# A change to a kernel

A Trainium2 kernel in raw Bass. Each change is traced through the code before it is run; then its result is given, and at the end why.

## The inputs

From the reference program:

~~~python
kernel_name = 'mk_gnn_resnorm_d2_gnn_r64_6d0bc6'
~~~

The reference program's inputs, by name, type and shape:

~~~text
x: float32 [100000, 64]
src: int32 [25000]
dst: int32 [25000]
edge_attr_32: float32 [25000, 32]
edge_weight: float32 [25000]
edge_weight_n2: float32 [25000]
L0_gnn_W: float32 [64, 64]
L0_gnn_b: float32 [64]
L0_gnn_deg_coeff: float32 [2]
L0_gnn_coeff_param: float32 [3]
L0_gnn_scale_param: float32 [1]
L1_gnn_We1: float32 [64, 160]
L1_gnn_be1: float32 [64]
L1_gnn_We2: float32 [64, 64]
L1_gnn_be2: float32 [64]
L1_gnn_Wn1: float32 [64, 128]
L1_gnn_bn1: float32 [64]
L1_gnn_Wn2: float32 [64, 64]
L1_gnn_bn2: float32 [64]
~~~

## The kernel

This version passes the check below. Parts that the changes do not touch are left out, as marked.

~~~python
import concourse.bass as bass
from concourse import mybir
from contextlib import ExitStack
F32 = mybir.dt.float32
I32 = mybir.dt.int32
BF16 = mybir.dt.bfloat16
ALU = mybir.AluOpType
ACT = mybir.ActivationFunctionType
AXX = mybir.AxisListType.X
class Chain:
    def __init__(self, eng, sem):
        self.eng, self.sem, self.n, self.passed = eng, sem, 0, 0
    def mark(self, ins):
        ins.then_inc(self.sem, 1)
        self.n += 1
        return self.n
    def need(self, n):
        self.eng.wait_ge(self.sem, self.passed + n)
        self.eng.nop(nofuse=True)
    def step(self, ins):
        self.need(self.mark(ins))
def wait(eng, sem, value):
    if isinstance(value, int) and value <= 0:
        return
    eng.wait_ge(sem, value)
    eng.nop(nofuse=True)
LAG, B_LAG = 5, 9
A_STEPS, B_STEPS = 62, 48
def over_groups(eng, groups, body, chain=None, per_pass=0, step=2, lag=LAG):
    passes = (groups - lag) // step
    assert lag + step * passes == groups and step % 2 == 0
    for i in range(lag):
        body(i, i % step, i // 2)
    n = chain.n if chain else 0
    with eng.Fori(0, passes) as k:
        if chain:
            chain.passed = k * per_pass
        for r in range(lag, lag + step):
            body(k * step + r, r % step, k * (step // 2) + r // 2)
    if chain:
        assert chain.n - n == per_pass, chain.n - n
        chain.n, chain.passed = n + passes * per_pass, 0
    for i in range(groups, groups + lag):
        body(i, i % step, i // 2)
def gnn(nc, x, src, dst, edge_attr, edge_w, edge_w2, W, b, deg_coeff, coeff_param, scale_param,
        We1, be1, We2, be2, Wn1, bn1, Wn2, bn2, out):
    N, F = x.shape
    E, EF = edge_attr.shape
    P = 128
    T = -(-E // P)
    G = 4
    GROUPS = T // G
    assert T == GROUPS * G
    FULL = E // T
    REST = E - FULL * T
    assert FULL == P - 1
    R = 8
    CH = P * R
    CHUNKS = 2 * GROUPS
    B_STEP = -(-(N - CH - GROUPS * CH) // (GROUPS - 1))
    B0 = N - CH - (GROUPS - 1) * B_STEP
    assert B0 <= GROUPS * CH and B_STEP <= CH
    EPS_LN, EPS_SIM = 1e-5, 1e-8
    SPLIT, LOW = 65023.5, 255.5
    PAD_KEY = N + P - 1
    SKIP = 1 << 20
    C = 2 * P
    assert P * C >= T * P and T < C and T * P <= 1 << 15 and PAD_KEY < 2 * 65024
    FILLER = float(2.0 ** 127)
    META = EF + 2
    ZR = -(-(N + 2 * P) // (GROUPS * P)) * P
    sums = nc.dram_tensor("prop_sums", [GROUPS * ZR, F], F32, kind="Internal").ap()
    prop = nc.dram_tensor("prop_sorted", [T * P, F], F32, kind="Internal").ap()
    meta = nc.dram_tensor("edge_rows", [T * P, META], F32, kind="Internal").ap()
    ctx = ExitStack()
    with ctx:
        def sb(name, shape, dt=F32):
            return ctx.enter_context(nc.sbuf_tensor(name, shape, dt))
        def ps(name):
            return ctx.enter_context(nc.psum_tensor(name, [P, 512], F32))
        def sem(name):
            return ctx.enter_context(nc.semaphore(name))
        ident = sb("ident", [P, P])
        lane = sb("lane", [P, 1], I32)
        edge_no = sb("edge_no", [P, T], I32)
        bits = sb("bits", [P, 7], I32)
        signs = sb("signs", [P, 7])
        turn = sb("turn", [P, 8])
        wt = sb("wt", [P, 9, P])
        w2x = sb("w2x", [P, F])
        wmean = sb("wmean", [P, 1])
        w2c = sb("w2c", [P, F])
        w2z = sb("w2z", [P, F])
        wh_w = sb("wh_w", [P, P])
        wc_w = sb("wc_w", [P, F])
        z_w = sb("z_w", [P, P])
        n2_w = sb("n2_w", [P, P])
        n2x = sb("n2x", [P, F])
        brow = sb("brow", [P, F])
        brow_c = sb("brow_c", [P, F])
        zrow = sb("zrow", [P, F])
        bn2_row = sb("bn2_row", [P, F])
        bn2_c = sb("bn2_c", [P, F])
        PARTS = (0, 32, 64)
        ROW_Z, ROW_N2, ROW_WH, ROW_C = range(4)
        ones_b = sb("ones_b", [65, P], BF16)
        rows8 = sb("rows8", [65, 4, R, F], BF16)
        part_b = sb("part_b", [P, 4, F], BF16)
        part = sb("part", [P, 4, F])
        left = sb("left", [P, 4, F])
        rmean = sb("rmean", [P, 3])
        be1_col = sb("be1_col", [P, 1])
        be2_col = sb("be2_col", [F, 1])
        bn1_col = sb("bn1_col", [P, 1])
        par = sb("par", [P, 6])
        par_work = sb("par_work", [P, 8])
        warm = sb("warm", [1, 1])
        cs = sb("cs", [P, 3])
        src_i = sb("src_i", [P, T], I32)
        dst_i = sb("dst_i", [P, T], I32)
        key = sb("key", [P, T + 1])
        key_next = sb("key_next", [P, T])
        key_prev = sb("key_prev", [P, T])
        more_too = sb("more", [P, G + T])
        more = more_too[:, G:G + T]
        link = sb("link", [P, T])
        last = sb("last", [P, T])
        src_at = sb("src_at", [P, T], I32)
        edge_at = sb("edge_at", [P, T], I32)
        sum_at = sb("sum_at", [P, T], I32)
        out_at = sb("out_at", [P, T], I32)
        edge = sb("edge", [P, T, META])
        y_all = sb("y_all", [P, T, 2 * F])
        y_flat = y_all[:, :, :].rearrange("p t f -> p (t f)")
        stage = y_all[:, 0:9, :]
        AT = 9 * 2 * F
        edge_st = y_flat[:, AT:AT + T * META].rearrange("p (t w) -> p t w", w=META)
        AT += T * META
        ef_st = y_flat[:, AT:AT + T * EF]
        AT += T * EF
        ZW = ZR // P * F
        zero = y_flat[:, AT:AT + ZW]
        ZERO_TILE = AT // (2 * F)
        AT += ZW
        order = [y_flat[:, AT + C * k:AT + C * (k + 1)] for k in range(2)]
# ... lines 146 to 163 left out
        run = [sb(f"run{q}", [F, G * P]) for q in range(2)]
        sm = [sb(f"sm{q}", [P, G, F]) for q in range(2)]
        carry = sb("carry", [F, 2])
        NE = 3 * G
# ... lines 168 to 208 left out
        a_link = sem("a_link"); a_msg = sem("a_msg"); a_msg_ps = sem("a_msg_ps"); a_links = sem("a_links")
        a_run = sem("a_run"); a_sum_ps = sem("a_sum_ps"); a_sum = sem("a_sum")
        a_acc = [sem("a_acc0"), sem("a_acc1")]; a_lin = [sem("a_lin0"), sem("a_lin1")]; a_chain = sem("a_chain")
        b_pl = [sem("b_pl0"), sem("b_pl1")]; b_pg = [sem("b_pg0"), sem("b_pg1")]
        b_more = sem("b_more"); b_pl_ps = sem("b_pl_ps"); b_mores = sem("b_mores"); b_run = sem("b_run")
# ... lines 214 to 217 left out
        b_o_ps = sem("b_o_ps"); b_sqo = sem("b_sqo"); b_out = sem("b_out")
        b_sct = [sem("b_sct0"), sem("b_sct1")]; b_chain = sem("b_chain")
        def live(i):
            return not isinstance(i, int) or 0 <= i < GROUPS
        def alive(d):
            return not isinstance(d, int) or 0 <= d < CHUNKS
        def least(a, b):
            return min(a, b) if isinstance(a, int) else a
        def grp(i):
            return bass.ds(i * G, G)
        def back(i):
            return bass.ds(i * -G + (GROUPS - 1) * G, G)
        PIECES = ((0, FULL // 16 * 16, T), (FULL // 16 * 16, FULL, T), (FULL, P, REST))
        def load_edges(eng, to, of, done, w=1):
            for lo, hi, n in PIECES:
                of_rows = of[lo * T:lo * T + (hi - lo) * n]
                if w == 1:
                    of_rows = of_rows.rearrange("(p t) -> p t", t=n)
                else:
                    of_rows = of_rows.rearrange("(p t) f -> p (t f)", t=n)
                eng.dma_start(to[lo:hi, 0:n * w], of_rows).then_inc(done, 16)
        def row(a, n=P):
            return a.rearrange("(a f) -> a f", a=1).to_broadcast([n, a.shape[0]])
        def chunk(a, r0):
            return a[bass.ds(r0, CH), :].rearrange("(p r) f -> p (r f)", r=R)
        def chunk_no(i, half, lag):
            return i * 2 + (half - lag)
        def chunk_row(i, half, lag):
            odd = (half - lag) % 2
            k = i + (half - lag - odd) // 2
            return k * B_STEP + B0 if odd else k * CH
        def flipped(a):
            n = a.shape[-1]
            assert a.ap[-1][0] == 1
            return bass.AP(a.tensor, a.offset + (n - 1), list(a.ap[:-1]) + [[-1, n]])
        N_ROWS, N_WEIGHT = 9, 14
        block = ctx.enter_context(nc.Block())
        @block.sync
        def _(sp):
            zeroed = []
            def zero_sums(pieces):
                for _ in range(min(pieces, GROUPS - len(zeroed))):
                    c = len(zeroed)
                    sp.dma_start(sums[c * ZR:(c + 1) * ZR, :].rearrange("(p r) f -> p (r f)", p=P), zero)\
                        .then_inc(sums_zero, 16)
                    zeroed.append(c)
            sp.wait_ge(src_pad, 1)
            load_edges(sp, src_i, src, src_in)
            sp.wait_ge(pads_set, 1)
            for a, t in ((dst, dst_i[:, :]), (edge_w, ew), (edge_w2, ew2)):
                load_edges(sp, t, a, edges_in)
            sp.dma_start(par[:, 0:3], row(coeff_param)).then_inc(params_in, 16)
            sp.dma_start(par[:, 3:4], row(scale_param)).then_inc(params_in, 16)
            sp.dma_start(par[:, 4:6], row(deg_coeff)).then_inc(params_in, 16)
            sp.wait_ge(zero_set, 2)
            load_edges(sp, ef_st, edge_attr, ef_in, EF)
            rows = [(w2x[0:F, :], W), (w2x[F:P, :], W),
                    (brow[:, :], row(b)), (bn2_row[:, :], row(bn2)),
                    (be1_col[0:F, :], be1.rearrange("(f a) -> f a", a=1)),
                    (be1_col[F:P, :], be1.rearrange("(f a) -> f a", a=1)),
                    (be2_col[:, :], be2.rearrange("(f a) -> f a", a=1)),
                    (bn1_col[0:F, :], bn1.rearrange("(f a) -> f a", a=1)),
                    (bn1_col[F:P, :], bn1.rearrange("(f a) -> f a", a=1))]
            assert len(rows) == N_ROWS
            for to, of in rows:
                sp.dma_start(to, of).then_inc(rows_in, 16)
            loads = [(stage[0:F, 0, 0:F], We1[:, F:P]), (stage[0:F, 0, F:P], We1[:, 0:F])]
            loads += [(stage[0:F, 1 + j, EF * j:EF * (j + 1)], We1[:, P:P + EF]) for j in range(G)]
            loads += [(stage[0:F, 5, 0:F], We2), (stage[0:F, 6, 0:F], Wn1[:, F:P]), (stage[0:F, 6, F:P], Wn1[:, 0:F]),
                      (stage[0:F, 7, 0:F], Wn1[:, 0:F]), (stage[F:P, 7, F:P], Wn1[:, 0:F]),
                      (stage[0:F, 8, 0:F], Wn2), (stage[F:P, 8, F:P], Wn2)]
            loads += [(stage[F:P, 5, 0:F], We2)]
            assert len(loads) == N_WEIGHT
            for to, of in loads:
                sp.dma_start(to, of).then_inc(weights_in, 16)
            sp.wait_ge(zero_set, 3)
            zero_sums(GROUPS)
            def body_a(i, q, h):
                for half in range(2):
                    d = chunk_no(i, half, 0)
                    if alive(d):
                        wait(sp, xd_t, d)
                        sp.dma_start(xd[:, :], chunk(x, chunk_row(i, half, 0))).then_inc(xd_in, 16)
                if live(i - 2):
                    wait(sp, a_sum, i - 2 + 1)
                    sp.dma_start(prop[bass.ds((i - 2) * (G * P), G * P), :].rearrange("(g p) f -> p g f", p=P),
                                 sm[q][:, :, :]).then_inc(a_lin[q], 16)
            def body_b(i, r, h):
                q = r % 2
                if live(i):
                    wait(sp, b_pl_ps, i - 1)
                    sp.dma_start(pl[q][:, :, 0:F],
                                 prop[bass.ds(i * -(G * P) + (GROUPS - 1) * (G * P), G * P), :]
                                 .rearrange("(g p) f -> p g f", p=P)).then_inc(b_pl[q], 16)
            over_groups(sp, GROUPS, body_a)
            sp.wait_ge(a_lin[0], 16 * ((GROUPS + 1) // 2))
            sp.wait_ge(a_lin[1], 16 * (GROUPS // 2))
            sp.wait_ge(xdt_set, CHUNKS)
            sp.wait_ge(zd_ps, CHUNKS)
            over_groups(sp, GROUPS, body_b, step=4, lag=B_LAG)
            sp.wait_ge(od_out, 16 * CHUNKS)
        @block.gpsimd
        def _(pool):
            ch = Chain(pool, pool_chain)
            nc.gpsimd.iota(edge_no[:, :], pattern=[[1, T]], base=0, channel_multiplier=T)
            nc.gpsimd.iota(lane[:, :], pattern=[[0, 1]], base=0, channel_multiplier=1).then_inc(consts_set, 1)
            pool.wait_ge(consts_set, 1)
            ch.step(nc.gpsimd.memset(dst_i[96:P, :], 0))
            ch.step(nc.gpsimd.memset(ew[96:P, :], 0.0))
            nc.gpsimd.memset(ew2[96:P, :], 0.0).then_inc(pads_set, 1)
            pool.wait_ge(pads_set, 1)
            ch.step(nc.gpsimd.memset(ident[:, :], 0.0))
            nc.gpsimd.affine_select(out=ident[:, :], in_=ident[:, :], compare_op=ALU.not_equal, fill=1.0,
                                    base=0, pattern=[[-1, P]], channel_multiplier=1).then_inc(consts_set, 1)
            pool.wait_ge(consts_set, 2)
            nc.gpsimd.memset(stage, 0.0).then_inc(zero_set, 1)
            pool.wait_ge(zero_set, 1)
            nc.gpsimd.memset(ef_st[96:P, REST * EF:T * EF], 0.0).then_inc(zero_set, 1)
            pool.wait_ge(zero_set, 2)
            nc.gpsimd.memset(zero, 0.0).then_inc(zero_set, 1)
            def gather(to, table, index, done):
                nc.gpsimd.indirect_dma_start(to, None, table, bass.IndirectOffsetOnAxis(ap=index, axis=0))\
                    .then_inc(done, 16)
            def scatter(table, index, of, done):
                nc.gpsimd.indirect_dma_start(table, bass.IndirectOffsetOnAxis(ap=index, axis=0), of, None,
                                             bounds_check=N - 1, oob_is_err=False).then_inc(done, 16)
            def tiles(i):
                return range(i * G, (i + 1) * G)
            def dst_at(t):
                return edge[:, t, EF + 1:EF + 2].bitcast(I32)
            def edges(i):
                for t in tiles(i):
                    gather(edge[:, t, :], meta, edge_at[:, t:t + 1], a_edge[i % 2])
            pool.wait_ge(at_set, 1)
            pool.wait_ge(meta_out, 16)
            edges(0)
            edges(1)
            for i in range(GROUPS + 3):
                q = i % 2
                if i < GROUPS:
                    wait(pool, a_edge[q], (i // 2 + 1) * (16 * G))
                    wait(pool, a_xt_ps, i - 1)
                    for j, t in enumerate(tiles(i)):
                        gather(xg[q][:, j, F:2 * F], x, src_at[:, t:t + 1], a_xg[q])
                        gather(xg[q][:, j, 0:F], x, dst_at(t), a_xg[q])
                if i + 2 < GROUPS:
                    edges(i + 2)
                if i == 2:
                    pool.wait_ge(sums_zero, 16 * GROUPS)
                    pool.wait_ge(flags_set, 1)
                if i >= 3:
                    wait(pool, a_sum, i - 3 + 1)
                    for j, t in enumerate(tiles(i - 3)):
                        scatter(sums, sum_at[:, t:t + 1], sm[1 - q][:, j, :], a_acc[1 - q])
            pool.wait_ge(a_acc[0], 16 * G * ((GROUPS + 1) // 2))
            pool.wait_ge(a_acc[1], 16 * G * (GROUPS // 2))
            for i in range(GROUPS + 5):
                q = i % 2
                if i < GROUPS:
                    wait(pool, b_v, i - 1)
                    for j, t in enumerate(tiles(GROUPS - 1 - i)):
                        gather(xg[q][:, j, 0:F], sums, dst_at(t), b_pg[q])
                if i == 2:
                    pool.wait_ge(od_out, 16 * CHUNKS)
                if i >= 5:
                    wait(pool, b_out, i - 5 + 1)
                    for j, t in enumerate(tiles(GROUPS - 1 - (i - 5))):
                        scatter(out, out_at[:, t:t + 1], sm[1 - q][:, j, :], b_sct[1 - q])
            pool.wait_ge(b_sct[0], 16 * G * ((GROUPS + 1) // 2))
            pool.wait_ge(b_sct[1], 16 * G * (GROUPS // 2))
        @block.tensor
        def _(pe):
            mm, tr = nc.tensor.matmul, nc.tensor.transpose
            pe.wait_ge(consts_set, 2)
            for n in range(2 * 8 + 1):
                pe.wait_ge(order_set, 2 * n + 2)
                tr(p_d[:, 0:P], order[0][:, 0:P], ident[:, :])
                tr(p_d[:, P:C], order[0][:, P:C], ident[:, :]).then_inc(order_ps, 1)
                if n == 9:
                    pe.wait_ge(weights_in, 16 * N_WEIGHT)
                    for k in range(9):
                        w_last = tr((p_w, p_z, p_s)[k // 4][:, (k % 4) * P:(k % 4 + 1) * P], stage[:, k, :],
                                    ident[:, :])
                    w_last.then_inc(wt_ps, 1)
            pe.wait_ge(weights_set, 1)
            pe.wait_ge(wt_set, 1)
            pe.wait_ge(order_read, 1)
            def rows_in_psum(p, kind, n):
                mm(p[:, 0:n * F], ones_b[:, :], rows8[:, kind, 0:n, :].rearrange("a r f -> a (r f)"),
                   start=True, stop=False)
            def with_row(p, left, right, kind):
                rows_in_psum(p, kind, R)
                for k in range(4):
                    s = slice(k * P, (k + 1) * P)
                    last_mm = mm(p[:, s], left[:, s], right, start=False, stop=k == 3)
                return last_mm
            def dense_in(i, half):
                d = chunk_no(i, half, 0)
                if alive(d):
                    wait(pe, xd_in, d * 16 + 16)
                    wait(pe, xdt_set, d)
                    for k in range(4):
                        last_mm = tr(p_d[:, k * P:(k + 1) * P], xd[:, k * P:(k + 1) * P], ident[:, :])
                    last_mm.then_inc(xd_t, 1)
            def dense_z(i, half):
                d = chunk_no(i, half, 1)
                if alive(d):
                    wait(pe, xdt_set, d + 1)
                    wait(pe, x1d_set, d)
                    with_row(p_e, xdt, z_w[:, :], ROW_Z).then_inc(zd_ps, 1)
            def dense_t(i, half):
                d = chunk_no(i, half, 3)
                if alive(d):
                    wait(pe, x1d_set, d + 1)
                    wait(pe, x1t_set, d)
                    of = x1d[(half - 3) % 2]
                    for k in range(4):
                        last_mm = tr(p_x[:, k * P:(k + 1) * P], of[:, k * P:(k + 1) * P], ident[:, :])
                    last_mm.then_inc(x1d_t, 1)
            def dense_h(i, half):
                d = chunk_no(i, half, 3)
                if alive(d):
                    wait(pe, x1t_set, d + 1)
                    wait(pe, hd_set, d)
                    mm(p_t[:, :], wt[:, 7, :], x1t[:, :], start=True, stop=True).then_inc(hd_ps, 1)
            def dense_o(i, half):
                d = chunk_no(i, half, 3)
                if alive(d):
                    wait(pe, hd_set, d + 1)
                    wait(pe, vd_set, d)
                    with_row(p_o, hd, n2_w[:, :], ROW_N2).then_inc(od_ps, 1)
            def body_a(i, q, h):
                if live(i):
                    wait(pe, a_xg[q], (h + 1) * (32 * G))
                    wait(pe, a_xt, i)
                    wait(pe, hd_set, chunk_no(i, 1, 4))
                    for j in range(G):
                        last_mm = tr(p_t[:, j * P:(j + 1) * P], xg[q][:, j, :], ident[:, :])
                    last_mm.then_inc(a_xt_ps, 1)
                if alive(chunk_no(i, 0, 3)):
                    wait(pe, a_run, least(i - 1, GROUPS))
                    wait(pe, a_links, least(i - 1, GROUPS))
                dense_t(i, 0)
                dense_in(i, 0)
                if alive(chunk_no(i, 0, 3)):
                    wait(pe, a_xt, least(i + 1, GROUPS))
                dense_h(i, 0)
                if live(i):
                    wait(pe, a_xt, i + 1)
                    wait(pe, a_dot, i * G)
                    wait(pe, a_y, i)
                    wait(pe, a_whc, i)
                    wait(pe, a_sum, i - 2)
                    rows_in_psum(p_w, ROW_WH, R)
                    for j in range(G):
                        mm(p_w[:, j * P:(j + 1) * P], xt[0][:, j * P:(j + 1) * P], wh_w[:, :], start=False,
                           stop=j == G - 1)
                    rows_in_psum(p_s, ROW_C, G)
                    for j in range(G):
                        last_mm = mm(p_s[:, j * F:(j + 1) * F], xt[0][:, j * P:(j + 1) * P], wc_w[:, :], start=False,
                                     stop=j == G - 1)
                    last_mm.then_inc(a_wh_ps, 1)
                    with_row(p_z, xt[0], z_w[:, :], ROW_Z).then_inc(a_wh_ps, 1)
                if isinstance(i, int) and i == 0:
                    pe.wait_ge(weights_set, 2)
                dense_z(i, 0)
                dense_o(i, 0)
                dense_t(i, 1)
                dense_in(i, 1)
                if alive(chunk_no(i, 1, 3)):
                    wait(pe, a_xt, least(i + 1, GROUPS))
                dense_h(i, 1)
                if live(i - 2):
                    wait(pe, a_run, i - 2 + 1)
                    wait(pe, a_whc, least(i + 1, GROUPS))
                    for j in range(G):
                        last_mm = tr(p_s[:, (G + j) * F:(G + j + 1) * F], run[q][:, j * P:(j + 1) * P],
                                     ident[0:F, 0:F])
                    last_mm.then_inc(a_sum_ps, 1)
                if live(i - 1):
                    wait(pe, a_msg, i - 1 + 1)
                    wait(pe, a_link, i - 1 + 1)
                    if alive(chunk_no(i, 1, 3)):
                        wait(pe, x1t_set, chunk_no(i, 1, 3) + 1)
                    for j in range(G):
                        last_mm = tr(p_x[:, j * P:(j + 1) * P], msgl[:, j, :], ident[:, :])
                    last_mm.then_inc(a_msg_ps, 1)
                dense_z(i, 1)
                dense_o(i, 1)
            def body_b(i, r, h):
                q = r % 2
                if live(i):
                    wait(pe, b_pl[q], (h + 1) * 16)
                    wait(pe, b_more, i + 1)
                    wait(pe, b_mores, i)
                    wait(pe, b_run, i)
                    for j in range(G):
                        last_mm = tr(p_x[:, j * P:(j + 1) * P], pl[q][:, j, :], ident[:, :])
                    last_mm.then_inc(b_pl_ps, 1)
                if live(i - 2):
                    wait(pe, b_xt, i - 2 + 1)
                    wait(pe, b_eft, i - 2 + 1)
                    wait(pe, b_h, i - 2)
                    mm(p_w[:, :], wt[:, 0, :], xt[q][:, :], start=True, stop=False)
                    for j in range(G):
                        last_mm = mm(p_w[:, j * P:(j + 1) * P], wt[:, 1 + j, :], eft, start=False, stop=j == G - 1)
                    last_mm.then_inc(b_h_ps, 1)
                if live(i - 3):
                    wait(pe, b_agg, i - 3 + 1)
                    wait(pe, b_n, i - 3)
                    mm(p_e[:, :], wt[:, 6, :], xt[1 - q][:, :], start=True, stop=True).then_inc(b_n_ps, 1)
                if live(i):
                    wait(pe, b_run, i + 1)
                    wait(pe, b_v, i)
                    for j in range(G):
                        last_mm = tr(p_s[:, j * F:(j + 1) * F], run[q][:, j * P:(j + 1) * P], ident[0:F, 0:F])
                    last_mm.then_inc(b_sum_ps, 1)
                if live(i - 1):
                    wait(pe, b_x1, i)
                    wait(pe, b_xt, i - 1)
                    for j in range(G):
                        last_mm = tr(p_t[:, j * P:(j + 1) * P], x1e[:, j, :], ident[:, :])
                    last_mm.then_inc(b_xt_ps, 1)
                    wait(pe, b_ef, i)
                    wait(pe, b_eft, i - 1)
                    tr(p_d[:, 0:P], efg, ident[:, :]).then_inc(b_ef_ps, 1)
                if live(i - 3):
                    wait(pe, b_n, i - 3 + 1)
                    wait(pe, b_out, i - 3)
                    rows_in_psum(p_o, ROW_N2, G)
                    for j in range(G):
                        last_mm = mm(p_o[:, j * F:(j + 1) * F], xt[1 - q][:, j * P:(j + 1) * P], n2x[:, :], start=False,
                                     stop=j == G - 1)
                    last_mm.then_inc(b_o_ps, 1)
                if live(i - 2):
                    wait(pe, b_h, i - 2 + 1)
                    wait(pe, b_m, i - 2)
                    mm(p_z[:, :], wt[:, 5, :], ht, start=True, stop=True).then_inc(b_m_ps, 1)
# ... lines 556 to 558 left out
        def _(act):
            A = nc.scalar.activation
# ... lines 561 to 581 left out
            for lo, hi, _ in PIECES[0:2]:
                act.dma_start(key_next[lo:hi, :], key[lo + 1:hi + 1, 0:T]).then_inc(shifts_in, 16)
                act.dma_start(key_prev[lo + 1:hi + 1, :], key[lo:hi, 0:T]).then_inc(shifts_in, 16)
            act.dma_start(key_next[P - 1:P, :], key[0:1, 1:T + 1]).then_inc(shifts_in, 16)
            act.dma_start(key_prev[0:1, 1:T], key[P - 1:P, 0:T - 1]).then_inc(shifts_in, 16)
            def dense_xt(i, half):
                d = chunk_no(i, half, 0)
                if alive(d):
                    wait(act, xd_t, d + 1)
                    wait(act, zd_ps, d)
                    nc.scalar.copy(xdt[:, :], p_d[:, :]).then_inc(xdt_set, 1)
            def dense_sq(i, half):
                d = chunk_no(i, half, 1)
                if alive(d):
                    wait(act, zd_ps, d + 1)
                    wait(act, var1_set, d)
                    A(sqd[:, :], p_e[:, :], ACT.Square).then_inc(sqd_set, 1)
# ... lines 599 to 624 left out
            def body_a(i, q, h):
                if live(i):
                    wait(act, a_xt_ps, i + 1)
                    wait(act, a_wh_ps, i * 2)
                    nc.scalar.copy(xt[0][:, :], p_t[:, :]).then_inc(a_xt, 1)
                dense_x1t(i, 0)
                if live(i - 1):
                    wait(act, a_msg_ps, i - 1)
                    nc.scalar.copy(msgl[:, :, F:2 * F],
                                   link[:, grp(i - 1)].unsqueeze(2).to_broadcast([P, G, F])).then_inc(a_link, 1)
                dense_silu(i, 0)
                if live(i):
                    wait(act, a_wh_ps, i * 2 + 1)
                    wait(act, a_n2, i)
                    A(sq[:, :, :], p_w[:, :].rearrange("p (g f) -> p g f", g=G), ACT.Square)
                    nc.scalar.copy(wh[:, :, 0:F], p_w[:, :].rearrange("p (g f) -> p g f", g=G)[:, :, 0:F])\
                        .then_inc(a_wh, 1)
                    wait(act, a_msg, i - 1)
                    nc.scalar.copy(whc[q][:, :, :].rearrange("p g f -> p (g f)"), p_s[:, 0:G * F]).then_inc(a_whc, 1)
                dense_sqv(i, 0)
                dense_sq(i, 0)
                dense_xt(i, 0)
                store(i, 0)
                if isinstance(i, int) and i == 2:
                    act.wait_ge(sums_zero, 16 * GROUPS)
                if live(i):
                    wait(act, a_wh_ps, i * 2 + 2)
                    nc.scalar.copy(y_all[:, grp(i), :].rearrange("p g f -> p (g f)"), p_z[:, :]).then_inc(a_y, 1)
                dense_x1t(i, 1)
                dense_silu(i, 1)
                if live(i - 1):
                    wait(act, a_msg_ps, i - 1 + 1)
                    wait(act, a_run, i - 1)
                    nc.scalar.copy(links[:, :], p_x[F:P, :]).then_inc(a_links, 1)
                dense_sqv(i, 1)
                dense_sq(i, 1)
                dense_xt(i, 1)
                store(i, 1)
            def flags(i, q):
                if live(i):
                    wait(act, b_pl_ps, i - 1)
                    nc.scalar.copy(pl[q][:, :, F:2 * F],
                                   more_too[:, bass.ds(i * -G + GROUPS * G, G)].unsqueeze(2).to_broadcast([P, G, F]))\
                        .then_inc(b_more, 1)
            def body_b(i, r, h):
                q = r % 2
                if isinstance(i, int) and i == 0:
                    flags(0, 0)
                if isinstance(i, int) and i == 2:
                    act.wait_ge(od_out, 16 * CHUNKS)
                    act.wait_ge(a_run, GROUPS)
                if live(i):
                    wait(act, b_pl_ps, i + 1)
                    wait(act, b_agg, i - 3)
                    nc.scalar.copy(mores[r], p_x[F:P, :]).then_inc(b_mores, 1)
                if not isinstance(i, int) or i + 1 < GROUPS:
                    flags(i + 1, 1 - q)
                if live(i - 2):
                    wait(act, b_h_ps, i - 2 + 1)
                    wait(act, b_m_ps, i - 2)
                    A(ht, p_w[:, :], ACT.Silu, bias=be1_col[:, :]).then_inc(b_h, 1)
                if live(i - 3):
                    wait(act, b_n_ps, i - 3 + 1)
                    wait(act, b_carry, i - 3 + 1)
                    A(xt[1 - q][0:F, :], p_e[0:F, :], ACT.Silu, bias=bn1_col[0:F, :]).then_inc(b_n, 1)
                if live(i):
                    wait(act, b_v, i + 1)
                    wait(act, b_var, i)
                    A(sq[:, :, :], wh[:, :, :], ACT.Square).then_inc(b_sq, 1)
                if live(i - 1):
                    wait(act, b_ef_ps, i)
                    wait(act, b_h_ps, i - 1)
                    nc.scalar.copy(eft, p_d[:, 0:P]).then_inc(b_eft, 1)
                if live(i):
                    wait(act, b_ef_ps, i)
                    nc.scalar.copy(efg.rearrange("p (g f) -> p g f", g=G), edge[:, back(i), 0:EF]).then_inc(b_ef, 1)
                if live(i - 3):
                    wait(act, b_o_ps, i - 3 + 1)
                    wait(act, b_var2, i - 3)
                    A(sqo, p_o[:, 0:G * F], ACT.Square).then_inc(b_sqo, 1)
                if live(i - 1):
                    wait(act, b_xt_ps, i)
                    wait(act, b_o_ps, i - 3 + 1)
                    nc.scalar.copy(xt[1 - q][:, :], p_t[:, :]).then_inc(b_xt, 1)
                if live(i - 2):
                    wait(act, b_m_ps, i - 2 + 1)
                    wait(act, b_agg, i - 2)
                    A(mt, p_z[0:F, :], ACT.Silu, bias=be2_col[:, :]).then_inc(b_m, 1)
            over_groups(act, GROUPS, body_a)
            act.wait_ge(xd_in, 16 * CHUNKS)
            act.wait_ge(zd_ps, CHUNKS)
            act.wait_ge(od_ps, CHUNKS)
            act.wait_ge(od_set, CHUNKS)
            over_groups(act, GROUPS, body_b, step=4, lag=B_LAG)
        @block.vector
        def _(dve):
            V = nc.vector
            TT, TS, STT, TTS = V.tensor_tensor, V.tensor_scalar, V.scalar_tensor_tensor, V.tensor_tensor_scan
            ch = Chain(dve, dve_chain)
            V.memset(src_i[96:P, :], PAD_KEY).then_inc(src_pad, 1)
            ch.step(V.memset(order[0][:, T:C], FILLER))
            dve.wait_ge(consts_set, 1)
            for k in range(7):
                t = ch.mark(TS(bits[:, k:k + 1], lane[:, :], k, 1, ALU.logical_shift_right, ALU.bitwise_and))
            ch.need(t)
            ch.step(TS(signs[:, :], bits[:, :], -2.0, 1.0, ALU.mult, ALU.add))
            ch.mark(TT(turn[:, 0:6], signs[:, 0:6], signs[:, 1:7], ALU.mult))
            ch.step(TS(turn[:, 6:7], signs[:, 6:7], -1.0, None, ALU.mult))
            dve.wait_ge(src_in, 48)
            ch.step(V.tensor_copy(src_f, src_i[:, :]))
            ch.mark(TS(sgn, src_f, SPLIT, -2.0, ALU.is_lt, ALU.mult))
            ch.step(TS(low, src_f, SPLIT, None, ALU.subtract))
            ch.step(STT(low, low, -1.0, low, ALU.mult, ALU.max))
            ch.step(TS(low.bitcast(I32), low, LOW, None, ALU.add))
            ch.mark(TS(sgn, sgn, 1.0, signs[:, 0:1], ALU.add, ALU.mult))
            ch.step(TS(low.bitcast(I32), low.bitcast(I32), 15, None, ALU.logical_shift_left))
            ch.step(TT(low.bitcast(I32), low.bitcast(I32), edge_no[:, :], ALU.bitwise_or))
            ch.mark(TT(order[0][:, 0:T], low, sgn, ALU.mult))
            ch.step(TS(order[0][:, T:C], order[0][:, T:C], signs[:, 0:1], None, ALU.mult))
            def pairs(a, bit):
                v = a.rearrange("p (a two b) -> p a two b", two=2, b=1 << bit)
                return v[:, :, 0, :], v[:, :, 1, :]
            def mirrored(a, bit):
                low_half, high_half = pairs(a, bit)
                return low_half, flipped(high_half)
            at = [0, 0]
            def compare(split, bit, done=None):
                lo, hi = split(order[at[0]], bit)
                at[0] = 1 - at[0]
                lo_to, hi_to = split(order[at[0]], bit)
                lower, higher = TT(lo_to, lo, hi, ALU.min), TT(hi_to, lo, hi, ALU.max)
                if done:
                    lower.then_inc(done, 1)
                    higher.then_inc(done, 1)
                else:
                    ch.mark(lower)
                    ch.step(higher)
            def turned(steps):
                at[1] += 1
                dve.wait_ge(order_ps, at[1])
                at[0] = steps % 2
                ch.step(V.tensor_copy(order[at[0]], p_d[:, 0:C]))
            def stage_of_columns(bits_of, split=pairs):
                for bit in bits_of:
                    compare(split if bit == bits_of[0] else pairs, bit)
            for k in range(1, 8):
                stage_of_columns(range(k - 1, -1, -1), mirrored)
            dve.wait_ge(params_in, 48)
            dve.wait_ge(edges_in, 16 * 9)
            ch.mark(V.tensor_copy(dst_f, dst_i[:, :]))
            ch.step(TS(ew2, ew2, par[:, 4:5], par[:, 5:6], ALU.mult, ALU.add))
            ch.step(TS(tmp_b, ew2, -1.0, None, ALU.mult))
            ch.mark(TT(tmp_a, ew2, tmp_b, ALU.min))
            ch.step(V.tensor_reduce(par_work[:, 4:5], par[:, 0:3], AXX, ALU.max))
            ch.mark(TS(par_work[:, 0:3], par[:, 0:3], par_work[:, 4:5], None, ALU.subtract))
            ch.step(TS(par_work[:, 5:6], par[:, 3:4], -1.0, None, ALU.mult))
            TT(par_work[:, 3:4], par_work[:, 5:6], par[:, 3:4], ALU.min).then_inc(exp_in, 1)
            for k in range(8, 16):
                first, second = ((turn[:, k - 8:k - 7],) * 2 if k < 14 else
                                 (signs[:, 6:7], turn[:, 6:7]) if k == 14 else (1.0, -1.0))
                assert at[0] == 0
                TS(order[0][:, 0:P], order[0][:, 0:P], first, None, ALU.mult).then_inc(order_set, 1)
                TS(order[0][:, P:C], order[0][:, P:C], second, None, ALU.mult).then_inc(order_set, 1)
                turned(k - 7)
                for bit in range(k - 8, -1, -1):
                    compare(pairs, bit, order_set if bit == 0 else None)
                assert at[0] == 0
                turned(7)
                if k == 9:
                    dve.wait_ge(exps, 2)
                    ch.step(STT(tmp_b, ew2, 0.0, tmp_a, ALU.max, ALU.add))
                    ch.mark(TT(base, tmp_b, ew, ALU.mult))
                    ch.step(TT(dst_f, src_f, dst_f, ALU.not_equal))
                    TT(edge_st[:, :, EF], base, dst_f, ALU.mult).then_inc(edge_st_set, 1)
                for bit in range(6, -1, -1):
                    compare(pairs, bit, order_set if bit == 0 and k == 15 else None)
            dve.wait_ge(order_ps, at[1] + 1)
            V.tensor_copy(val, p_d[:, 0:T + 1]).then_inc(order_read, 1)
# ... lines 803 to 805 left out
            ch.step(TS(edge_at[:, :], val[:, 0:T].bitcast(I32), 17, 17, ALU.logical_shift_left,
                       ALU.logical_shift_right))
            ch.step(TS(tag, tag.bitcast(I32), LOW, None, ALU.subtract))
            ch.step(STT(tag, flip, 1.0, tag, ALU.add, ALU.mult))
            TS(key[:, :], tag, SPLIT, None, ALU.add).then_inc(key_set, 1)
            V.memset(key_prev[0:1, 0:1], -1.0).then_inc(prev_set, 1)
            dve.wait_ge(key_set, 1)
            TS(src_at[:, :], key[:, 0:T], float(N - 1), None, ALU.min).then_inc(at_set, 1)
            ch.step(STT(par_work[:, 6:7], par[:, 3:4], 0.0, par_work[:, 3:4], ALU.max, ALU.add))
            ch.step(V.tensor_reduce(par_work[:, 5:6], par_work[:, 0:3], AXX, ALU.add))
            ch.step(V.reciprocal(par_work[:, 7:8], par_work[:, 5:6]))
# ... lines 817 to 819 left out
            ch.step(V.memset(wc_w[:, :], 0.0))
            ch.step(V.memset(n2_w[:, :], 0.0))
            V.memset(ones_b[:, :], 1.0)
            V.memset(carry[:, :], 0.0)
            V.memset(more_too[:, 0:G], 0.0)
            ch.step(V.memset(rows8[:, :, :, :], 0.0))
            dve.wait_ge(rows_in, 16 * N_ROWS)
            centred = ((w2c, w2x, wmean[:, :]), (brow_c, brow, rmean[:, 0:1]), (bn2_c, bn2_row, rmean[:, 1:2]))
            for _, of, mean in centred:
                t = ch.mark(V.tensor_reduce(mean, of[:, :], AXX, ALU.add))
            ch.need(t)
            for _, _, mean in centred:
                t = ch.mark(TS(mean, mean, 1.0 / F, None, ALU.mult))
            ch.need(t)
            for to, of, mean in centred:
                ch.mark(TS(to[:, :], of[:, :], mean, None, ALU.subtract))
            ch.step(TT(w2z[:, :], ident[:, 0:F], ident[:, F:P], ALU.add))
            ch.mark(TS(zrow[:, :], brow_c[:, :], cs[:, 2:3], None, ALU.mult))
            ch.step(TS(w2z[:, :], w2z[:, :], -1.0 / F, None, ALU.add))
            for lo, hi in ((0, F), (F, P)):
                ch.mark(V.tensor_copy(wh_w[lo:hi, lo:hi], w2x[lo:hi, :]))
            ch.step(STT(w2z[:, :], w2c[:, :], cs[:, 2:3], w2z[:, :], ALU.mult, ALU.add))
            ch.mark(V.tensor_copy(wc_w[0:F, :], w2c[0:F, :]))
            ch.mark(V.tensor_copy(z_w[0:F, 0:F], w2z[0:F, :]))
            ch.mark(V.tensor_copy(z_w[F:P, F:P], w2z[F:P, :]))
            for kind, of in ((ROW_Z, zrow), (ROW_N2, bn2_c), (ROW_WH, brow), (ROW_C, brow_c)):
                t = ch.mark(V.tensor_copy(left[:, kind, :], of[:, :]))
            ch.need(t)
            for k, p0 in enumerate(PARTS):
                rows_ins = V.tensor_copy(rows8[p0:p0 + 1, :, :, :],
                                         left[p0:p0 + 1, :, :].unsqueeze(2).to_broadcast([1, 4, R, F]))
                if k < 2:
                    ch.mark(rows_ins)
                    ch.step(V.tensor_copy(part_b[:, :, :], left[:, :, :]))
                    ch.step(V.tensor_copy(part[:, :, :], part_b[:, :, :]))
                    ch.step(TT(left[:, :, :], left[:, :, :], part[:, :, :], ALU.subtract))
                else:
                    rows_ins.then_inc(weights_set, 1)
            dve.wait_ge(wt_set, 1)
            ch.step(V.tensor_reduce(rmean[:, 2:3], wt[:, 8, :], AXX, ALU.add))
            ch.step(TS(rmean[:, 2:3], rmean[:, 2:3], 1.0 / F, None, ALU.mult))
            ch.mark(V.tensor_copy(n2x[F:P, :], ident[F:P, F:P]))
            ch.mark(TS(n2_w[0:F, 0:F], wt[0:F, 8, 0:F], rmean[0:F, 2:3], None, ALU.subtract))
            ch.mark(TS(n2x[0:F, :], wt[0:F, 8, 0:F], rmean[0:F, 2:3], None, ALU.subtract))
            TS(n2_w[F:P, F:P], wt[F:P, 8, F:P], rmean[F:P, 2:3], None, ALU.subtract).then_inc(weights_set, 1)
            dve.wait_ge(shifts_in, 96)
            ch.mark(TT(more, key[:, 0:T], key_next[:, :], ALU.is_equal))
            t = ch.mark(TT(link[:, :], key[:, 0:T], key_prev[:, :], ALU.is_equal))
            ch.mark(TT(last[:, :], key[:, 0:T], key_next[:, :], ALU.not_equal))
            ch.need(t)
            ch.step(STT(sum_at[:, :], more, float(SKIP), key[:, 0:T], ALU.mult, ALU.add))
            STT(out_at[:, :], link[:, :], float(SKIP), key[:, 0:T], ALU.mult, ALU.add).then_inc(flags_set, 1)
            dve.wait_ge(flags_set, 1)
            def r8(a):
                return a[:, :].rearrange("p (r f) -> p r f", f=F)
            V1, V2 = slice(NE, NE + R), slice(NE + R, NE + 2 * R)
            def bc(a, n):
                return a.unsqueeze(2).to_broadcast([P, a.shape[1], n])
            def halves(a):
                return a.rearrange("p g (h f) -> p (g h) f", f=F)
            def rsqrt_step(ch, k, n):
                if k:
                    ch.need(ch.root)
                y, v, w = ry[:, 0:n], rv[:, 0:n], rw[:, 0:n]
                if k == 0:
                    ins = TS(w.bitcast(I32), v.bitcast(I32), 1, None, ALU.logical_shift_right)
                elif k == 1:
                    ins = TS(y.bitcast(I32), w.bitcast(I32), -1.0, float(0x5F3759DF), ALU.mult, ALU.add)
                elif k % 3 == 2:
                    ins = TT(w, y, y, ALU.mult)
                elif k % 3 == 0:
                    ins = STT(w, w, -0.5, v, ALU.mult, ALU.mult)
                else:
                    ins = STT(y, w, 1.5, y, ALU.add, ALU.mult)
                ch.root = ch.mark(ins)
            ROOT_STEPS = 11
            def variances(ch, cols):
                return ch.mark(TS(rv[:, cols], raw[:, cols], 1.0 / F, EPS_LN, ALU.mult, ALU.add))
            def dense_x1(i, half):
                d = chunk_no(i, half, 2)
                if alive(d):
                    wait(dve, vd_set, d - 1)
                    TT(r8(x1d[half % 2]), r8(p_e), bc(ry[:, V1], F), ALU.mult).then_inc(x1d_set, 1)
            def dense_out(i, half):
                d = chunk_no(i, half, 5)
                if alive(d):
                    wait(dve, od_out, d * 16)
                    TT(r8(od), r8(vd[(half - 5) % 2]), bc(ry[:, V2], F), ALU.mult).then_inc(od_set, 1)
            def dense_v(i, half):
                d = chunk_no(i, half, 4)
                if alive(d):
                    wait(dve, od_ps, d + 1)
                    wait(dve, od_set, d - 1)
                    TT(vd[half % 2][:, :], p_o[:, :], x1d[half % 2][:, :], ALU.add).then_inc(vd_set, 1)
            def dense_var1(i, half):
                d = chunk_no(i, half, 1)
                if alive(d):
                    wait(dve, sqd_set, d + 1)
                    V.tensor_reduce(raw[:, V1], r8(sqd), AXX, ALU.add).then_inc(var1_set, 1)
            def dense_var2(i, half):
                d = chunk_no(i, half, 4)
                if alive(d):
                    wait(dve, sqv_set, d + 1)
                    V.tensor_reduce(raw[:, V2], r8(sqv), AXX, ALU.add).then_inc(var2_set, 1)
# ... lines 924 to 926 left out
            def begin_roots(i, half):
                wait(dve, var1_set, least(chunk_no(i, half, 2) + 1, CHUNKS))
                wait(dve, var2_set, least(chunk_no(i, half, 5) + 1, CHUNKS))
                ch.need(variances(ch, slice(NE, NE + 2 * R)))
            def body_a(i, q, h):
# ... lines 932 to 940 left out
                if old:
                    t = ch.mark(TT(dot[1 - q][:, :], dot[1 - q][:, :], ry[:, 0:G], ALU.mult))
                dense_x1(i, 0)
                if old:
# ... lines 945 to 948 left out
                if old:
                    ch.need(t)
                    t = ch.mark(TT(sc1[:, :], sc1[:, :], sc2[:, :], ALU.add))
                dense_var2(i, 0)
                if old:
                    ch.need(t)
                    t = ch.mark(TT(sc1[:, :], sc1[:, :], edge[:, grp(i - 1), EF], ALU.mult))
                dense_var1(i, 0)
                if old:
                    ch.need(t)
                    wait(dve, a_whc, i)
                    wait(dve, a_msg_ps, i - 1)
                    TT(msgl[:, :, 0:F], whc[1 - q][:, :, :], bc(sc1[:, :], F), ALU.mult).then_inc(a_msg, 1)
                roots = alive(chunk_no(i, 1, 2)) or alive(chunk_no(i, 1, 5))
                if roots:
                    begin_roots(i, 1)
                if live(i):
                    wait(dve, a_wh, i + 1)
                    for j in range(G):
                        STT(wh[:, j, F:2 * F], p_w[:, j * P + F:(j + 1) * P], 1.0, wh[:, j, 0:F], ALU.mult, ALU.mult,
                            accum_out=dot[q][:, j:j + 1]).then_inc(a_dot, 1)
                if roots:
# ... lines 971 to 983 left out
                if live(i):
                    wait(dve, a_n2, i + 1)
                    t = ch.mark(TT(sc2[:, :], n2[:, :, 0], n2[:, :, 1], ALU.mult))
                if old:
                    wait(dve, a_msg_ps, i)
# ... lines 989 to 993 left out
                if live(i):
                    ch.need(t)
                    t = ch.mark(TS(rv[:, 0:G], sc2[:, :], EPS_SIM ** 2, None, ALU.max))
                dense_var2(i, 1)
                dense_var1(i, 1)
                if live(i - 2):
                    wait(dve, a_sum_ps, i - 2 + 1)
                    wait(dve, a_acc[q], (h - 1) * (16 * G))
                    wait(dve, a_lin[q], (h - 1) * 16)
                    TT(sm[q][:, :, :], p_s[:, G * F:2 * G * F].rearrange("p (g f) -> p g f", f=F),
                       bc(last[:, grp(i - 2)], F), ALU.mult).then_inc(a_sum, 1)
                if live(i):
                    ch.need(t)
# ... lines 1007 to 1009 left out
            def body_b(i, r, h):
                q = r % 2
                roots = live(i - 1) or live(i - 4)
                if live(i - 1):
                    wait(dve, b_sq, i)
                    V.tensor_reduce(raw[:, 0:2 * G], halves(sq[:, :, :]), AXX, ALU.add).then_inc(b_var, 1)
                if live(i - 4):
                    wait(dve, b_sqo, i - 4 + 1)
                    V.tensor_reduce(raw[:, 2 * G:NE], sqo.rearrange("p (g f) -> p g f", f=F), AXX, ALU.add)\
                        .then_inc(b_var2, 1)
                if roots:
                    wait(dve, b_var, least(i, GROUPS))
                    wait(dve, b_var2, least(i - 3, GROUPS))
                    ch.need(variances(ch, slice(0, NE)))
                    rsqrt_step(ch, 0, NE)
                if live(i - 3):
                    wait(dve, b_m, i - 3 + 1)
                    TTS(flipped(xt[1 - q][0:F, :]), flipped(mores[(r + 1) % 4]), flipped(mt), carry[:, q:q + 1],
                        ALU.mult, ALU.add).then_inc(b_agg, 1)
                if roots:
                    rsqrt_step(ch, 1, NE)
                    rsqrt_step(ch, 2, NE)
                if live(i - 3):
                    wait(dve, b_agg, i - 3 + 1)
                    V.tensor_copy(carry[:, 1 - q:2 - q], xt[1 - q][0:F, 0:1]).then_inc(b_carry, 1)
                if roots:
                    rsqrt_step(ch, 3, NE)
                if live(i):
                    wait(dve, b_mores, i + 1)
                    wait(dve, b_sum_ps, i - 1)
                    TTS(flipped(run[q][:, :]), flipped(mores[r]), flipped(p_x[0:F, :]),
                        0.0 if isinstance(i, int) and i == 0 else run[1 - q][:, 0:1], ALU.mult, ALU.add)\
                        .then_inc(b_run, 1)
                if roots:
                    for k in range(4, ROOT_STEPS):
                        rsqrt_step(ch, k, NE)
                    ch.need(ch.root)
                if live(i - 1):
                    wait(dve, b_xt_ps, i - 1)
                    TT(halves(x1e), halves(wh[:, :, :]), bc(ry[:, 0:2 * G], F), ALU.mult).then_inc(b_x1, 1)
                if live(i - 4):
                    wait(dve, b_sct[q], (h - 2) * (16 * G))
                    TT(sm[q][:, :, :], p_o[:, 0:G * F].rearrange("p (g f) -> p g f", f=F),
                       bc(ry[:, 2 * G:NE], F), ALU.mult).then_inc(b_out, 1)
                if live(i):
                    wait(dve, b_x1, i)
                    wait(dve, b_sum_ps, i + 1)
                    TT(wh[:, :, F:2 * F], p_s[:, 0:G * F].rearrange("p (g f) -> p g f", f=F),
                       y_all[:, back(i), F:2 * F], ALU.add)
                    wait(dve, b_pg[q], (h + 1) * (16 * G))
                    TT(wh[:, :, 0:F], xg[q][:, :, 0:F], y_all[:, back(i), 0:F], ALU.add).then_inc(b_v, 1)
            over_groups(dve, GROUPS, body_b, ch, B_STEPS, step=4, lag=B_LAG)
_INS = ['x', 'src', 'dst', 'edge_attr_32', 'edge_weight', 'edge_weight_n2', 'L0_gnn_W', 'L0_gnn_b',
        'L0_gnn_deg_coeff', 'L0_gnn_coeff_param', 'L0_gnn_scale_param', 'L1_gnn_We1', 'L1_gnn_be1', 'L1_gnn_We2',
        'L1_gnn_be2', 'L1_gnn_Wn1', 'L1_gnn_bn1', 'L1_gnn_Wn2', 'L1_gnn_bn2']
_OUTS = [((100000, 64), 'float32')]
def kernel(**inputs):
# ... lines 1067 to 1072 left out
    for name in _INS:
        a = _np.ascontiguousarray(inputs[name])
        arrays[f"in_{name}_dram"] = a
        args.append(nc.dram_tensor(f"in_{name}_dram", a.shape, _mybir.dt.from_np(a.dtype), kind="ExternalInput").ap())
    for i, (shape, dtype) in enumerate(_OUTS):
        dt = _mybir.dt.from_np(_np.dtype(dtype))
        args.append(nc.dram_tensor(f"out_{i}_dram", shape, dt, kind="ExternalOutput").ap())
# ... lines 1080 to 1083 left out
~~~

## The check

Each version is built for the chip and then run in the instruction-level simulator with its race detector on. The run must end, and the outputs must be finite and agree with the reference within bounds. A version can fail by a data race, a semaphore race, a deadlock, NaN or inf, wrong values, a read of memory that it has not written, or a refusal by the build. The simulator fills memory that was never written with NaN and refuses most reads of bytes that still belong to an earlier tile.

## Change 1, to the kernel above

~~~diff
--- before.py
+++ after.py
@@ -69,7 +69,8 @@
     FILLER = float(2.0 ** 127)
     META = EF + 2
     ZR = -(-(N + 2 * P) // (GROUPS * P)) * P
-    sums = nc.dram_tensor("prop_sums", [GROUPS * ZR, F], F32, kind="Internal").ap()
+    sums_all = nc.dram_tensor("prop_sums", [GROUPS * ZR + T * P, F], F32, kind="Internal").ap()
+    sums = sums_all[0:GROUPS * ZR, :]
     prop = nc.dram_tensor("prop_sorted", [T * P, F], F32, kind="Internal").ap()
     meta = nc.dram_tensor("edge_rows", [T * P, META], F32, kind="Internal").ap()
     ctx = ExitStack()
@@ -293,15 +294,17 @@
             sp.wait_ge(zero_set, 3)
             zero_sums(GROUPS)
             def body_a(i, q, h):
-                for half in range(2):
+                def load(half):
                     d = chunk_no(i, half, 0)
                     if alive(d):
                         wait(sp, xd_t, d)
                         sp.dma_start(xd[:, :], chunk(x, chunk_row(i, half, 0))).then_inc(xd_in, 16)
-                if live(i - 2):
-                    wait(sp, a_sum, i - 2 + 1)
-                    sp.dma_start(prop[bass.ds((i - 2) * (G * P), G * P), :].rearrange("(g p) f -> p g f", p=P),
-                                 sm[q][:, :, :]).then_inc(a_lin[q], 16)
+                load(0)
+                if live(i - 3):
+                    wait(sp, a_sum, i - 3 + 1)
+                    sp.dma_start(prop[bass.ds((i - 3) * (G * P), G * P), :].rearrange("(g p) f -> p g f", p=P),
+                                 sm[1 - q][:, :, :]).then_inc(a_lin[1 - q], 16)
+                load(1)
             def body_b(i, r, h):
                 q = r % 2
                 if live(i):
@@ -339,6 +342,9 @@
                 nc.gpsimd.indirect_dma_start(to, None, table, bass.IndirectOffsetOnAxis(ap=index, axis=0))\
                     .then_inc(done, 16)
             def scatter(table, index, of, done):
+                nc.gpsimd.indirect_dma_start(table, bass.IndirectOffsetOnAxis(ap=index, axis=0), of, None)\
+                    .then_inc(done, 16)
+            def scatter_some(table, index, of, done):
                 nc.gpsimd.indirect_dma_start(table, bass.IndirectOffsetOnAxis(ap=index, axis=0), of, None,
                                              bounds_check=N - 1, oob_is_err=False).then_inc(done, 16)
             def tiles(i):
@@ -368,7 +374,7 @@
                 if i >= 3:
                     wait(pool, a_sum, i - 3 + 1)
                     for j, t in enumerate(tiles(i - 3)):
-                        scatter(sums, sum_at[:, t:t + 1], sm[1 - q][:, j, :], a_acc[1 - q])
+                        scatter(sums_all, sum_at[:, t:t + 1], sm[1 - q][:, j, :], a_acc[1 - q])
             pool.wait_ge(a_acc[0], 16 * G * ((GROUPS + 1) // 2))
             pool.wait_ge(a_acc[1], 16 * G * (GROUPS // 2))
             for i in range(GROUPS + 5):
@@ -382,7 +388,7 @@
                 if i >= 5:
                     wait(pool, b_out, i - 5 + 1)
                     for j, t in enumerate(tiles(GROUPS - 1 - (i - 5))):
-                        scatter(out, out_at[:, t:t + 1], sm[1 - q][:, j, :], b_sct[1 - q])
+                        scatter_some(out, out_at[:, t:t + 1], sm[1 - q][:, j, :], b_sct[1 - q])
             pool.wait_ge(b_sct[0], 16 * G * ((GROUPS + 1) // 2))
             pool.wait_ge(b_sct[1], 16 * G * (GROUPS // 2))
         @block.tensor
@@ -867,7 +873,10 @@
             t = ch.mark(TT(link[:, :], key[:, 0:T], key_prev[:, :], ALU.is_equal))
             ch.mark(TT(last[:, :], key[:, 0:T], key_next[:, :], ALU.not_equal))
             ch.need(t)
-            ch.step(STT(sum_at[:, :], more, float(SKIP), key[:, 0:T], ALU.mult, ALU.add))
+            ch.mark(TT(key_next[:, :], more, key_next[:, :], ALU.mult))
+            ch.step(STT(key_prev[:, :], edge_no[:, :], float(GROUPS * ZR), more, ALU.add, ALU.mult))
+            ch.step(TT(key_prev[:, :], key_prev[:, :], key_next[:, :], ALU.subtract))
+            ch.step(TT(sum_at[:, :], key_prev[:, :], key[:, 0:T], ALU.add))
             STT(out_at[:, :], link[:, :], float(SKIP), key[:, 0:T], ALU.mult, ALU.add).then_inc(flags_set, 1)
             dve.wait_ge(flags_set, 1)
             def r8(a):
~~~

### Trace

1. Hunks in order.
- `sums_all` is a DRAM tensor of `GROUPS * ZR + T * P` rows; `sums` becomes its first `GROUPS * ZR` rows.
- SP `body_a`: chunk load 0, then the `prop` store of group i-3 from `sm[1 - q]` onto `a_lin[1 - q]`, then chunk load 1. Before, both loads came first and the store was of group i-2 from `sm[q]`.
- `scatter` loses its bounds check; `scatter_some` keeps it.
- The sums scatter targets `sums_all` through `scatter`; the out scatter uses `scatter_some`.
- DVE: `sum_at` is built by four instructions that overwrite `key_next` and `key_prev`.

2. Sizes. The asserts need 2·GROUPS·1024 to cover N = 100000, hence GROUPS ≥ 49, and B_LAG 9 with step 4 fits 49. Taking GROUPS = 49 as a worked case, T = 196, ZR = ceil(100256/6272)·128 = 2048 and GROUPS·ZR = 100352. `sums_all` has 100352 + 25088 = 125440 rows. `zero_sums` writes 49 slices of 2048 rows of `sums`, exactly 100352. The slice starts at offset 0, so gathers with `table=sums` address the same rows as before.

3. Does every scatter index stay in bounds without the check? `edge_no` is p·196 + t, from 0 to 127·196 + 195 = 25087. With `more` = 1 the formula gives (edge_no + 100352) − key_next + key, and key_next equals key, so the row is edge_no + 100352, at most 125439. With `more` = 0 it gives key, at most PAD_KEY = 100127, below 100352. All values are below 2^24, so fp32 is exact. In bounds.

4. Could two rows collide? Rows above 100351 are unique by `edge_no`. Rows below are keys of the last edge of a sorted run, one per key. The pads share 100127, and only the last of them has `more` = 0. The skill page on DMA engines requires unique indices within one scatter; `ALU.is_equal` against `key_next` supplies that.

5. Does a skipped edge now damage a row that is read? Gathers from `sums` use `dst_at(t)`, whose node numbers are below N. The dump rows and row 100127 are never gathered. The dump rows need no zeroing, since they are only written. The first scatter still follows `pool.wait_ge(sums_zero, 16 * GROUPS)` and `flags_set`.

6. Can the filler key poison `key_next * more`? `key_next[P-1, T-1]` comes from `key[0, T]`, made from FILLER. Lines between `val` and `tag` are left out. The printed tail converts a 32-bit integer, subtracts 255.5, applies the flip factor and adds 65023.5. An integer of 32 bits converts to a finite float, so zero times it stays finite if `flip` is finite, as the real keys need.

7. Operands. `STT(key_prev, edge_no, float, more, add, mult)` has an int32 tensor in0 and an fp32 in1, all in SBUF on partitions 0 to 127. The engine converts integer inputs to fp32, and the passing `TS(signs, bits, ...)` also takes int32 arithmetic input. Start quadrants match. `edge_no` was written by Pool before `lane`, has no later writer, and DVE has already used it in the sort keys.

8. SP store indices. For i = 3, q = 1: group 0 from `sm[0]`, `a_lin[0]`. DVE wrote group 0 at i = 2 into `sm[0]`. For i = 20: group 17, odd, from `sm[1]`. Last: i = 51, group 48 from `sm[0]`; the epilogue runs to i = 53. Totals are 25 stores on `a_lin[0]` and 24 on `a_lin[1]`, matching `16 * ((GROUPS + 1) // 2)` and `16 * (GROUPS // 2)`.

9. Does DVE overwrite `sm` before the later store has read it? At i = 6 DVE writes group 4 into `sm[0]` after `a_lin[0] >= (3-1)*16 = 32`, which is groups 0 and 2. Group 2 is stored at SP i = 5. For the wait, group 2's store is issued only after `a_sum >= 3`, and DVE's group-2 write waited for `a_lin[0] >= 16`. Two stores on one semaphore are therefore never in flight together.

10. Could the store between the loads deadlock? At SP i = 10, load 1 (chunk 21) now follows `a_sum >= 8`, produced by DVE at i = 9. That needs PE's `a_sum_ps` 8 in PE i = 9, before PE's `dense_in(10, 1)`. DVE i = 9 waits for stores up to group 5, issued at SP i = 8. Each of these steps lies in a trip before SP's i = 10. The left-out parts of DVE `body_a` are not judged; in the printed lines the old order required `a_sum` 9 at the end of SP i = 10, a stronger demand.

11. The DVE flag sequence on the chain, relative marks:
- mark 1: `more` reads `key_next`
- mark 2 (`t`): `link` reads `key_prev`
- mark 3: `ch.mark(TT(last[:, :], key[:, 0:T], key_next[:, :], ALU.not_equal))`
- `ch.need(t)` waits for 2
- mark 4: `ch.mark(TT(key_next[:, :], more, key_next[:, :], ALU.mult))`.

RAW on `more` is covered by mark 2. The `key_prev` write follows `link`, mark 2, also covered.

12. Is the read of `key_next` by `last` ordered before the write at mark 4? The wait covers 2, while `last` signals 3. No other wait stands between the two. The old instruction here wrote `sum_at`, which `last` does not touch, so the short wait was enough before. VectorE's queue is FIFO, and on silicon stale values in `last` would need the later write to pass the earlier reads. The Trainium skill (VectorE page) says the DRAIN does not make a same-engine read-after-write safe; for write-after-read it does not say.

13. How does the printed code treat the same shape elsewhere? In `body_b` the `x1e` instruction reads `wh`, and before DVE rewrites `wh` there is `wait(dve, b_x1, i)`, a wait on DVE's own increment. `dense_x1` has `wait(dve, vd_set, d - 1)` and `dense_v` has `wait(dve, od_set, d - 1)` for buffers DVE itself read. `ry`, read by `dense_x1`, is rewritten only after a later chain mark has been waited for. Thus the printed reuse sites examined have a completion wait between reader and writer; the `key_next` pair has none.

14. The rest of the sequence: `ch.step` on `key_prev` waits for mark 5 and so covers mark 4; the subtract reads both finished operands; `sum_at` is stepped before `flags_set`. Nothing further there.

15. Weighing. Indices, uniqueness, SP counts and liveness close. What stays open is one unordered pair on `key_next`, present on every schedule. If the detector accepts queue order for a write after a read, the version passes with right values. If it wants a semaphore, as the self-waits suggest, it reports this pair in the setup phase before any output exists. The forecast is a data race, with little confidence over a pass.

Verdict before the run: it fails with a data race (chance of passing: 47 in 100).

### Result

The version passed the check. It also gave the right result on a Trainium2 chip.

## Why change 1 passed

A near version failed with a data race:

~~~text
RaceCondition: Single-core race (core 0)
WRITE(prop_sums) without proper synchronization with prior op WRITE(prop_sums) that updates a_acc0 to 32, but this WRITE only waited on a_acc0 >= 0. Both are SDMA packets (numbered per (queue, engine) ring, over the whole run, in the order their producers registered them): prior is packet #57 on SWDGE queue 0 (qPoolDynamic) engine 4; current is packet #58 on SWDGE queue 0 (qPoolDynamic) engine 4: same ring (engine 4), but no packet from #57 up to (not including) #58 carries DMB or WB, and a bit on the later packet itself orders nothing before it. Remedy: DMB or WB on the earlier packet (or one [cut]
[cut]
~~~

From that version to this one:

~~~diff
--- before.py
+++ after.py
@@ -70,5 +70,6 @@
     META = EF + 2
     ZR = -(-(N + 2 * P) // (GROUPS * P)) * P
-    sums = nc.dram_tensor("prop_sums", [GROUPS * ZR, F], F32, kind="Internal").ap()
+    sums_all = nc.dram_tensor("prop_sums", [GROUPS * ZR + T * P, F], F32, kind="Internal").ap()
+    sums = sums_all[0:GROUPS * ZR, :]
     prop = nc.dram_tensor("prop_sorted", [T * P, F], F32, kind="Internal").ap()
     meta = nc.dram_tensor("edge_rows", [T * P, META], F32, kind="Internal").ap()
@@ -86,5 +87,4 @@
         bits = sb("bits", [P, 7], I32)
         signs = sb("signs", [P, 7])
-        spare = sb("spare", [P, 1])
         turn = sb("turn", [P, 8])
         wt = sb("wt", [P, 9, P])
@@ -375,5 +375,5 @@
                     wait(pool, a_sum, i - 3 + 1)
                     for j, t in enumerate(tiles(i - 3)):
-                        scatter(sums, sum_at[:, t:t + 1], sm[1 - q][:, j, :], a_acc[1 - q])
+                        scatter(sums_all, sum_at[:, t:t + 1], sm[1 - q][:, j, :], a_acc[1 - q])
             pool.wait_ge(a_acc[0], 16 * G * ((GROUPS + 1) // 2))
             pool.wait_ge(a_acc[1], 16 * G * (GROUPS // 2))
@@ -737,5 +737,4 @@
             ch.mark(TT(turn[:, 0:6], signs[:, 0:6], signs[:, 1:7], ALU.mult))
             ch.step(TS(turn[:, 6:7], signs[:, 6:7], -1.0, None, ALU.mult))
-            ch.step(TS(spare[:, :], lane[:, :], float(N + P), None, ALU.add))
             dve.wait_ge(src_in, 48)
             ch.step(V.tensor_copy(src_f, src_i[:, :]))
@@ -876,5 +875,5 @@
             ch.need(t)
             ch.mark(TT(key_next[:, :], more, key_next[:, :], ALU.mult))
-            ch.step(TS(key_prev[:, :], more, spare[:, :], None, ALU.mult))
+            ch.step(STT(key_prev[:, :], edge_no[:, :], float(GROUPS * ZR), more, ALU.add, ALU.mult))
             ch.step(TT(key_prev[:, :], key_prev[:, :], key_next[:, :], ALU.subtract))
             ch.step(TT(sum_at[:, :], key_prev[:, :], key[:, 0:T], ALU.add))
~~~

The easiest place to break was the destination rows of the `sums_all` scatters. Pool issues four per group, waiting only on `a_sum`, with no completion wait between them. A row named by two such scatters would be two unordered writes. The DMA page says nothing orders two DMAs short of the completion semaphore, and the message applies this even on one ring.

The deciding line is `STT(key_prev[:, :], edge_no[:, :], float(GROUPS * ZR), more, ALU.add, ALU.mult)`. Where `more` is 1, the final row is `GROUPS * ZR` plus p·T + t, different for every partition and column. With GROUPS = 49 these are rows 100352 to 125439, inside the enlarged tensor and outside every key row. Where `more` is 0, the row is the key, written only by the last edge of its run.

The near version used `spare` = lane + `float(N + P)`, giving rows 100128 to 100255. These differ across one column but repeat in every column. Its message shows a write of `prop_sums` against a prior one that takes `a_acc0` to 32, with only `a_acc0 >= 0` waited for. The pair is likely two group-0 scatters sharing a lane's dump row. The near version's effect on a chip is not run; those rows are never gathered.

The trace in hindsight. Step 15 went wrong. It expected a report on `ch.mark(TT(key_next[:, :], more, key_next[:, :], ALU.mult))` after the read by `last` because `ch.need(t)` covers only mark 2; the pair is unordered, but it was not reported. The PSUM page calls the VectorE queue strict FIFO, and the hazard that the VectorE page measures is a later read missing an earlier write; for write-after-read it does not say, so neither explains why the pair was not reported. Step 15 also drew its forecast from the self-waits that step 13 had correctly listed; they guard other pairs. The same line stands unchanged in the near version, whose reported race was on `prop_sums`, reached later.

Step 4 had the right fact, that dump rows are unique by `edge_no`, but justified it by the rule for indices within one scatter. It never asked about scatters in flight together. The Pool loop, `wait(pool, a_sum, i - 3 + 1)` followed by four scatters, showed that uniqueness must hold across columns and groups.

To carry over. When unwanted rows of an indirect scatter are redirected to dump rows instead of being skipped, check that the rows are distinct across all scatters in flight, not just within one.
